# A change to a kernel

A Trainium2 kernel in Tile for eight cores. Each change is traced through the code before it is run; then its result is given, and at the end why.

## The inputs

From the reference program:

~~~python
kernel_name = 'mk_xattn_ffn_d1_seqx_r8_2f834d'
~~~

The reference program's inputs, by name, type and shape, before any split over the cores:

~~~text
x: bfloat16 [32, 128, 128]
ctx_1024: bfloat16 [32, 128, 128]
L0_xattn_wq_w: bfloat16 [16, 128, 8]
L0_xattn_wq_b: bfloat16 [16, 8]
L0_xattn_wk_w: bfloat16 [16, 128, 8]
L0_xattn_wk_b: bfloat16 [16, 8]
L0_xattn_wv_w: bfloat16 [16, 128, 8]
L0_xattn_wv_b: bfloat16 [16, 8]
L0_xattn_wo_w: bfloat16 [128, 128]
L0_xattn_wo_b: bfloat16 [128]
L0_ffn_norm_w: bfloat16 [128]
L0_ffn_w1: bfloat16 [512, 128]
L0_ffn_w3: bfloat16 [512, 128]
L0_ffn_w2: bfloat16 [128, 512]
L0_ffn_gate_w: bfloat16 [8, 128]
L0_ffn_a1: bfloat16 [8, 16, 128]
L0_ffn_b1: bfloat16 [8, 512, 16]
L0_ffn_a3: bfloat16 [8, 16, 128]
L0_ffn_b3: bfloat16 [8, 512, 16]
L0_ffn_a2: bfloat16 [8, 16, 512]
L0_ffn_b2: bfloat16 [8, 128, 16]
~~~

## The kernel

This version passes the check below.

~~~python
from contextlib import ExitStack
import concourse.bass as bass
from concourse import libnrt, mybir
BF = mybir.dt.bfloat16
F16 = mybir.dt.float16
F32 = mybir.dt.float32
I32 = mybir.dt.int32
U32 = mybir.dt.uint32
ALU = mybir.AluOpType
ACT = mybir.ActivationFunctionType
AX = mybir.AxisListType
GS = 256.0
CORES = ("core_a", "core_b", "hbm")
def input_shard_spec():
    return {
        "x": (CORES, None, None),
        "ctx_1024": (CORES, None, None),
    }
def kernel(tc, ins, outs):
    nc = tc.nc
    out = outs[0]
    I = {k: v[:] for k, v in ins.items()}
    PS = bass.MemoryType.PSUM
    V, S, T, P = nc.vector, nc.scalar, nc.tensor, nc.gpsimd
    with (
        tc.tile_pool(name="sb", bufs=1) as sb,
        tc.tile_pool(name="ps", bufs=7, space=PS) as ps,
        tc.tile_pool(name="acc", bufs=1, space=PS) as acc,
        ExitStack() as stack,
    ):
        def st(shape, dt, name):
            return sb.tile(shape, dt, name=name)
        def pt(shape, dt, name):
            return ps.tile(shape, dt, name=name, tag="r")
        def mm(o, lhsT, rhs, first=True):
            T.matmul(o, lhsT=lhsT, rhs=rhs, start=first, stop=True, skip_group_check=not first)
        def dma(eng, name, shape, src, dst=None):
            t = st(shape, BF, name)
            eng.dma_start(out=t[:] if dst is None else dst(t[:]), in_=src)
            return t
        every = st([128, 8, 2, 256], BF, "every")
        oview = out[:].rearrange("b s d -> (b s) d").rearrange("(r g p i) d -> g p r (i d)", r=8, g=2, i=2)
        with tc.manual_schedule():
            consts = constants(nc, I, st, dma)
            tcc = stack.enter_context(tc.collective(replica_groups=[list(range(8))], shared_outs=[every[:]], sems=2))
            mine = body(nc, I, st, pt, mm, dma, acc, sb, consts)
            for arm in tc.SwitchCoreId([mybir.EngineType.Pool, mybir.EngineType.SP], n=256):
                r = arm.logical % 8
                phys = [libnrt.logical_to_physical_core_id(arm.logical - r + k, arm.node_id_4) for k in range(8)]
                if r:
                    pa = libnrt.PhysicalAddress.from_phys(phys[0], node_id=arm.node_id_4)
                    for g in range(2):
                        tcc.remote_dma(
                            every[:, r, g],
                            mine[g][:],
                            remote_sem=tcc.sems[g],
                            pid=pa.pnc,
                            routing_id=pa.rid,
                            dma_engine_mask=libnrt.get_dma_mask_from_physical(arm.pa.phys, phys[0]),
                        )
                else:
                    tcc.wait_entry_barrier(synchronizes=[every[:]])
                    total = sum(bin(libnrt.get_dma_mask_from_physical(phys[k], phys[0])).count("1") for k in range(1, 8))
                    for g in range(2):
                        nc.sync.dma_start(out=oview[g][:, 0], in_=mine[g][:])
                        tcc.wait_inc(tcc.sems[g], total, acquire=[every[:]])
                        nc.sync.dma_start(out=oview[g][:, 1:8], in_=every[:, 1:8, g])
def constants(nc, I, st, dma):
    V, S, T, P = nc.vector, nc.scalar, nc.tensor, nc.gpsimd
    SP = nc.sync
    pair = "(g p i) d -> p g (i d)"
    flat = lambda t: t.rearrange("p g i d -> p g (i d)")
    S.preload_act_table_set("natural_log_exp_and_others")
    xs = dma(SP, "xs", [128, 2, 2, 128], I["x"].rearrange("b s d -> (b s) d").rearrange(pair, g=2, i=2), flat)
    ctx = dma(S, "ctx", [128, 2, 2, 128], I["ctx_1024"].rearrange("b s d -> (b s) d").rearrange(pair, g=2, i=2), flat)
    wn = st([48, 1024], BF, "wn")
    SP.dma_start(out=wn[0:16], in_=I["L0_xattn_wk_w"].rearrange("h d k -> h (d k)"))
    P.dma_start(out=wn[16:32], in_=I["L0_xattn_wv_w"].rearrange("h d k -> h (d k)"))
    P.dma_start(out=wn[32:48], in_=I["L0_xattn_wq_w"].rearrange("h d k -> h (d k)"))
    warm = st([128, 512], BF, "warm")
    V.memset(warm[:], 0.0)
    row0 = st([128, 128], BF, "row0")
    V.memset(row0[:], 0.0)
    V.memset(row0[0:1], 1.0)
    bkv = st([128, 256], BF, "bkv")
    V.memset(bkv[:], 0.0)
    SP.dma_start(out=bkv[0:1, 0:128], in_=I["L0_xattn_wk_b"].rearrange("h k -> (h k)").unsqueeze(0))
    S.dma_start(out=bkv[0:1, 128:256], in_=I["L0_xattn_wv_b"].rearrange("h k -> (h k)").unsqueeze(0))
    bq = dma(SP, "bq", [128, 1], I["L0_xattn_wq_b"].rearrange("h k -> (h k)").unsqueeze(1))
    sixteenth = st([1, 128], BF, "sixteenth")
    V.memset(sixteenth[:], 1.0 / 16)
    eps1 = st([128, 1], F32, "eps1")
    V.memset(eps1[:], 1e-5)
    eps2 = st([128, 1], F32, "eps2")
    V.memset(eps2[:], 1e-11)
    ident = st([128, 128], BF, "ident")
    P.memset(ident[:], 1.0)
    P.affine_select(out=ident[:], in_=ident[:], pattern=[[-1, 128]], compare_op=ALU.is_equal, fill=0.0, base=0, channel_multiplier=1)
    gmask = st([128, 16, 8], F32, "gmask")
    P.memset(gmask[:], 8.0 ** -0.5 / GS)
    pidx = st([128, 1], I32, "pidx")
    P.iota(pidx[:], pattern=[[0, 1]], base=0, channel_multiplier=1)
    P.affine_select(out=gmask[:], in_=gmask[:], pattern=[[-8, 16], [0, 8]], compare_op=ALU.is_ge, fill=0.0, base=0, channel_multiplier=1)
    P.affine_select(out=gmask[:], in_=gmask[:], pattern=[[8, 16], [0, 8]], compare_op=ALU.is_ge, fill=0.0, base=7, channel_multiplier=-1)
    return xs, ctx, wn, bq, bkv, warm, row0, sixteenth, eps1, eps2, ident, gmask, pidx
def body(nc, I, st, pt, mm, dma, acc, sb, consts):
    V, S, T, P = nc.vector, nc.scalar, nc.tensor, nc.gpsimd
    SP = nc.sync
    xs, ctx, wn, bq, bkv, warm, row0, sixteenth, eps1, eps2, ident, gmask, pidx = consts
    def fill(n, cols=512, p=None):
        if n == 0:
            return
        p = pt([128, 512], F32, "warm_p") if p is None else p
        for _ in range(n):
            mm(p[:, 0:cols], warm[:, 0:128], warm[:, 0:cols])
    fill(5)
    fill(1, 256)
    ecr = lambda t: t.rearrange("p e c r -> p e (c r)")
    dpc = lambda t: t.rearrange("d p c -> d (p c)")
    b1n = dma(SP, "b1n", [128, 8, 4, 16], I["L0_ffn_b1"].rearrange("e (p c) r -> p e (c r)", c=4), ecr)
    b3n = dma(SP, "b3n", [128, 8, 4, 16], I["L0_ffn_b3"].rearrange("e (p c) r -> p e (c r)", c=4), ecr)
    w2n = dma(P, "w2n", [128, 128, 4], I["L0_ffn_w2"], dpc)
    a2n = dma(P, "a2n", [128, 128, 4], I["L0_ffn_a2"].rearrange("e r f -> (e r) f"), dpc)
    w1n = dma(SP, "w1n", [128, 4, 128], I["L0_ffn_w1"].rearrange("(p c) d -> p c d", c=4))
    w3n = dma(SP, "w3n", [128, 4, 128], I["L0_ffn_w3"].rearrange("(p c) d -> p c d", c=4))
    gaten = dma(SP, "gaten", [8, 128], I["L0_ffn_gate_w"])
    normw = dma(SP, "normw", [128, 1], I["L0_ffn_norm_w"].unsqueeze(1))
    won = dma(SP, "won", [128, 128], I["L0_xattn_wo_w"])
    bo = dma(SP, "bo", [1, 128], I["L0_xattn_wo_b"].unsqueeze(0))
    a1n = dma(SP, "a1n", [128, 128], I["L0_ffn_a1"].rearrange("e r d -> (e r) d"))
    a3n = dma(SP, "a3n", [128, 128], I["L0_ffn_a3"].rearrange("e r d -> (e r) d"))
    b1c = st([128, 4, 8, 16], BF, "b1c")
    P.tensor_copy(b1c[:], b1n[:].rearrange("p e c r -> p c e r"))
    block1 = st([128, 128], F16, "block1")
    P.tensor_scalar(out=block1[:], in0=gmask[:].rearrange("p h k -> p (h k)"), scalar1=0.0, scalar2=None, op0=ALU.is_gt)
    b3c = st([128, 4, 8, 16], BF, "b3c")
    P.tensor_copy(b3c[:], b3n[:].rearrange("p e c r -> p c e r"))
    b2n = dma(P, "b2n", [128, 8, 16], I["L0_ffn_b2"].rearrange("e d r -> d e r"))
    normf = st([128, 1], F32, "normf")
    P.tensor_copy(normf[:], normw[:])
    def norm_stats(src, name, between=None):
        stats = st([128, 2, 6], F32, name + "_st")
        mv = st([128, 2, 2], F32, name + "_mv")
        for b in range(2):
            V.bn_stats(out=stats[:, b], in_=src[:, b])
            if b == 0 and between is not None:
                between()
        for b in range(2):
            V.bn_aggr(out=mv[:, b], in_=stats[:, b])
        return mv
    def inv_std(mv, scale, bias, name):
        rs = st([128, 2], F32, name + "_rs")
        inv_std_ln(rs, mv, scale, bias)
        return inv_std_exp(rs)
    def inv_std_exp(rs):
        S.activation(rs[:], rs[:], ACT.Exp, scale=-0.5)
        return rs
    def inv_std_ln(rs, mv, scale, bias):
        S.activation(rs[:], mv[:, :, 1], ACT.Ln, scale=scale, bias=bias[:])
    def norm_one(dst, src, mv, rs, b):
        V.tensor_scalar(out=dst[:, b], in0=src[:, b], scalar1=mv[:, b, 0:1], scalar2=rs[:, b : b + 1], op0=ALU.subtract, op1=ALU.mult)
    def norm_apply(src, mv, rs, name):
        dst = st([128, 2, 128], F16, name)
        for b in range(2):
            norm_one(dst, src, mv, rs, b)
        return dst
    gm = gmask[:].rearrange("p h k -> p (h k)")
    Y0 = acc.tile([128, 2, 2, 128], F32, name="Y0")
    epart = st([128, 1], F32, "epart")
    mva = norm_stats(xs[:, 0], "ln1_0")
    mvb = norm_stats(xs[:, 1], "ln1_1")
    ctxT = st([128, 4, 128], BF, "ctxT")
    def ctx_mm(g):
        p = pt([128, 2, 128], BF, "ctx_p")
        for i in range(2):
            T.transpose(p[:, i], ctx[:, g, i], ident[:])
        return p
    ctx_p0 = ctx_mm(0)
    ctx_p1 = ctx_mm(1)
    wqkv_p = pt([128, 8, 48], BF, "wqkv_p")
    for k in range(8):
        T.transpose(wqkv_p[:, k], wn[:].rearrange("h (d k) -> h d k", k=8)[:, :, k], ident[0:48, 0:48])
    rsa = inv_std(mva, 1.0, eps1, "ln1_0")
    rsb = st([128, 2], F32, "ln1_1_rs")
    inv_std_ln(rsb, mvb, 1.0, eps1)
    S.copy(ctxT[:, 2:4], ctx_p1[:])
    V.tensor_copy(ctxT[:, 0:2], ctx_p0[:])
    y0 = norm_apply(xs[:, 0], mva, rsa, "y0")
    ident16 = st([128, 128], F16, "ident16")
    V.tensor_copy(ident16[:], ident[:])
    negid = st([128, 128], F16, "negid")
    V.tensor_scalar(out=negid[:], in0=ident[:], scalar1=-1.0 / GS, scalar2=None, op0=ALU.mult)
    center = st([128, 128], F16, "center")
    V.tensor_scalar(out=center[:], in0=ident[:], scalar1=-1.0 / 128, scalar2=None, op0=ALU.add)
    wqkv = st([128, 48, 8], BF, "wqkv")
    S.copy(wqkv[:, 0:32], wqkv_p[:, :, 0:32].rearrange("p k h -> p h k"))
    inv_std_exp(rsb)
    V.tensor_copy(wqkv[:, 32:48], wqkv_p[:, :, 32:48].rearrange("p k h -> p h k"))
    y1 = norm_apply(xs[:, 1], mvb, rsb, "y1")
    wkv2 = wqkv[:, 0:32].rearrange("p h k -> p (h k)")
    wq2 = wqkv[:, 32:48].rearrange("p h k -> p (h k)")
    kv = [st([128, 2, 256], F16, "kv%d" % g) for g in range(2)]
    kv_p = [None, None]
    yT = [st([128, 256], F16, "yT%d" % g) for g in range(2)]
    qT = [st([128, 128, 2], F16, "qT%d" % g) for g in range(2)]
    q_p = [None, None]
    def kv_bias(g):
        kv_p[g] = [pt([128, 256], F32, "kv_p") for _ in range(2)]
        for i in range(2):
            mm(kv_p[g][i][:], row0[:], bkv[:])
    def kv_mm(g):
        for i in range(2):
            mm(kv_p[g][i][:], ctxT[:, 2 * g + i], wkv2, False)
    def kv_evac(g):
        S.copy(kv[g][:, 0], kv_p[g][0][:])
        (V.tensor_copy if g == 0 else S.copy)(kv[g][:, 1], kv_p[g][1][:])
    def yT_mm(g, y):
        p = pt([128, 2, 128], F16, "yT_p")
        for i in range(2):
            T.transpose(p[:, i], y[:, i], ident16[:])
        return p
    def yT_evac(g, p):
        (S.copy if g == 0 else V.tensor_copy)(yT[g][:], p[:].rearrange("p i s -> p (i s)"))
    def q_mm(g):
        q_p[g] = pt([128, 2, 128], F32, "q_p")
        mm(q_p[g][:].rearrange("p i s -> p (i s)"), wq2, yT[g][:])
    def q_evac(g):
        S.activation(qT[g][:].rearrange("p s i -> p i s"), q_p[g][:], ACT.Identity, bias=bq[:])
    G = [st([128, 2, 128], F16, "G%d" % g) for g in range(2)]
    def g_mm(g, b):
        p = pt([128, 128], F32, "g_p")
        h = slice(64 * b, 64 * b + 64)
        for i in range(2):
            mm(p[:], kv[g][h, i, 0:128], kv[g][h, i, 128:256], i == 0)
        V.tensor_tensor(out=G[g][:, b], in0=p[:], in1=gm, op=ALU.mult)
    kv_bias(0)
    kv_mm(0)
    yT_p0 = yT_mm(0, y0)
    kv_evac(0)
    yT_evac(0, yT_p0)
    kv_bias(1)
    g_mm(0, 0)
    g_mm(0, 1)
    q_mm(0)
    q_evac(0)
    yT_p1 = yT_mm(1, y1)
    yT_evac(1, yT_p1)
    kv_mm(1)
    kv_evac(1)
    Y = [[Y0[:, 0], Y0[:, 1]], [None, None]]
    woT = st([128, 128], F16, "woT")
    gateT = st([128, 8], F16, "gateT")
    gateN = st([128, 8], F16, "gateN")
    a13T = st([128, 2, 128], BF, "a13T")
    b2T = st([128, 128], BF, "b2T")
    w13T = st([128, 2, 4, 128], BF, "w13T")
    b13T = st([128, 2, 4, 128], BF, "b13T")
    w2T = st([128, 4, 128], BF, "w2T")
    a2T = st([128, 4, 128], BF, "a2T")
    def logits(g):
        p = pt([128, 2, 128], F32, "l_p")
        q = qT[g][:].rearrange("p s i -> p (s i)")
        for b in range(2):
            mm(p[:, b], q[:, 128 * b : 128 * b + 128], G[g][:, b], b == 0)
        return p[:].rearrange("p b (h k) -> p (b h) k", k=8)
    def sub_max(g, l3):
        mx = st([128, 32], F32, "mx%d" % g)
        V.tensor_reduce(out=mx[:], in_=l3, axis=AX.X, op=ALU.max)
        d = st([128, 2, 128], F16, "d%d" % g)
        V.tensor_tensor(out=d[:].rearrange("p b (h k) -> p (b h) k", k=8), in0=l3, in1=mx[:].unsqueeze(2).broadcast_to([128, 32, 8]), op=ALU.subtract)
        return d
    def softmax_exp(g, d, p=None):
        p = pt([128, 2, 128], F32, "dT_p") if p is None else p
        for b in range(2):
            mm(p[:, b], d[:, b], ident16[:], b == 0)
        exT = st([128, 256], F16, "exT%d" % g)
        S.activation(exT[:], p[:].rearrange("p b s -> p (b s)"), ACT.Exp, scale=GS)
        return p, exT
    def softmax_den(e):
        den = pt([128, 256], F32, "den")
        mm(den[:], block1[:], e[1][:])
        return den
    def softmax_ln(g, den):
        lnd = st([128, 256], F16, "lnd%d" % g)
        S.activation(lnd[:], den[:], ACT.Ln)
        return lnd
    def softmax_norm(g, e, lnd):
        pf = e[0][:].rearrange("p b s -> p (b s)")
        mm(pf, negid[:], lnd[:], False)
        prT = st([128, 128, 2], F16, "prT%d" % g)
        S.activation(prT[:].rearrange("p s i -> p (s i)"), pf, ACT.Exp, scale=GS)
        return prT
    def base_x(g, j):
        mm(Y[g][j].rearrange("p i d -> p (i d)"), ident[:], xs[:, g].rearrange("p i d -> p (i d)"), g == 1 or j == 0)
    def attn_out(g, prT, j):
        for i in range(2):
            mm(Y[g][j][:, i], prT[:, :, i], woT[:], False)
    def transpose_t(g, t):
        p = pt([128, 2, 128], F16, "tT_p")
        for i in range(2):
            T.transpose(p[:, i], t[:, i], ident16[:])
        return st([128, 2, 128], F16, "tT%d" % g), p
    def evac_t(tp, i):
        V.tensor_scalar(out=tp[0][:, i], in0=tp[1][:, i], scalar1=normf[:], scalar2=None, op0=ALU.mult)
    def evac_t_act(tp):
        S.activation(tp[0][:], tp[1][:], ACT.Copy, scale=normf[:])
    def neg_mean(mv, rs):
        nm = st([128, 2], F32, "nm")
        V.scalar_tensor_tensor(out=nm[:], in0=mv[:, :, 0], scalar=-1.0, in1=rs[:], op0=ALU.mult, op1=ALU.mult)
        return nm
    def norm_apply_act(src, rs, nm, name):
        dst = st([128, 2, 128], F16, name)
        for b in range(2):
            S.activation(dst[:, b], src[:, b], ACT.Identity, scale=rs[:, b : b + 1], bias=nm[:, b : b + 1])
        return dst
    def gate_mm(g, tT, gl=None):
        gl = pt([128, 2, 8], F32, "gl_p") if gl is None else gl
        for i in range(2):
            mm(gl[:, i], tT[:, i * 128 : i * 128 + 128], gateT[:], i == 0)
        return gl
    def gate(g, gl):
        m8 = st([128, 2, 8], F32, "m8_%d" % g)
        i8 = st([128, 2, 8], U32, "i8_%d" % g)
        for i in range(2):
            V.max(out=m8[:, i], in_=gl[:, i])
        for i in range(2):
            V.max_index(out=i8[:, i], in_max=m8[:, i], in_values=gl[:, i])
        ib = st([128, 2, 2], BF, "ib%d" % g)
        V.tensor_copy(ib[:], i8[:, :, 0:2].rearrange("p i j -> p j i"))
        return m8, ib
    def mask_mm(ib, j, p=None):
        p = pt([128, 2, 128], BF, "ibc")[:] if p is None else p
        for i in range(2):
            T.transpose(p[:, i], ib[:, j, i : i + 1].broadcast_to([128, 128]), ident[:])
        return p
    M = [st([128, 2, 256], BF, "M%d" % g) for g in range(2)]
    D = [st([128, 256], BF, "D%d" % g) for g in range(2)]
    um = [st([128, 2, 2, 256], BF, "um%d" % g) for g in range(2)]
    def mask(g, p):
        V.tensor_scalar(out=M[g][:, 0], in0=p, scalar1=epart[:], scalar2=None, op0=ALU.is_equal)
    def mask_diff(g, p):
        V.scalar_tensor_tensor(out=D[g][:], in0=p, scalar=epart[:], in1=M[g][:, 0], op0=ALU.is_equal, op1=ALU.subtract)
    def mask_second(g):
        P.tensor_tensor(out=M[g][:, 1], in0=D[g][:], in1=M[g][:, 0], op=ALU.add)
    def lora_mm(g, tT):
        u_p = pt([128, 2, 256], F32, "u_p")
        for a in range(2):
            mm(u_p[:, a], a13T[:, a], tT, a == 0)
        return u_p
    def lora_evac(g, u_p):
        u = st([128, 2, 256], BF, "u%d" % g)
        S.copy(u[:], u_p[:])
        return u
    def lora_mask(g, u, j):
        m = M[g][:, 0] if j == 0 else D[g][:]
        if g == 0 or j == 0:
            V.tensor_tensor(out=um[g][:, j], in0=u[:], in1=m.unsqueeze(1).broadcast_to([128, 2, 256]), op=ALU.mult)
        else:
            for a in range(2):
                P.tensor_tensor(out=um[g][:, j, a], in0=u[:, a], in1=m, op=ALU.mult)
    wts = [None, None]
    def slot_diff(m8, rs, g):
        dm = st([128, 2], F32, "dm%d" % g)
        P.tensor_tensor(out=dm[:], in0=m8[:, :, 0], in1=m8[:, :, 1], op=ALU.subtract)
        P.tensor_tensor(out=dm[:], in0=dm[:], in1=rs[:], op=ALU.mult)
        return dm
    def slot_weights(g, dm):
        th = st([128, 2], F32, "th%d" % g)
        S.activation(th[:], dm[:], ACT.Tanh, scale=0.5)
        w = st([128, 2, 2], F32, "wts%d" % g)
        P.tensor_scalar(out=w[:, 0], in0=th[:], scalar1=0.5, scalar2=0.5, op0=ALU.mult, op1=ALU.add)
        P.tensor_scalar(out=w[:, 1], in0=th[:], scalar1=-0.5, scalar2=0.5, op0=ALU.mult, op1=ALU.add)
        wts[g] = w
    def eight(p, f0, f1):
        for c in range(4):
            T.transpose(p[:, c], f0(c), ident[:])
        for c in range(4):
            T.transpose(p[:, 4 + c], f1(c), ident[:])
    def inv_std_steps(mv, name):
        h = st([128, 2], F32, name + "_h")
        w = st([128, 2], F32, name + "_rs")
        a = st([128, 2], F32, name + "_a")
        c = (1.0 + 1e-6) / 2
        steps = [
            lambda: V.tensor_scalar(out=h[:], in0=mv[:, :, 1], scalar1=c, scalar2=0.5e-11, op0=ALU.mult, op1=ALU.add),
            lambda: V.tensor_scalar(out=w[:].bitcast(I32), in0=h[:].bitcast(I32), scalar1=-0.5, scalar2=float(0x5F3759DF - 0x400000), op0=ALU.mult, op1=ALU.add),
        ] + [
            lambda: V.tensor_tensor(out=a[:], in0=w[:], in1=w[:], op=ALU.mult),
            lambda: V.tensor_tensor(out=a[:], in0=a[:], in1=h[:], op=ALU.mult),
            lambda: V.scalar_tensor_tensor(out=w[:], in0=a[:], scalar=-1.5, in1=w[:], op0=ALU.add, op1=ALU.mult),
        ] * 2
        it = iter(steps)
        return w, lambda: next(it)()
    def residual16(g):
        y = st([128, 2, 128], F16, "res%d" % g)
        S.copy(y[:], Y[g][0])
        return y
    w13_p = Y0[:].rearrange("p j i d -> p (j i d)").bitcast(BF).rearrange("p (c f) -> p c f", c=8)
    w13f = w13T[:].rearrange("p a c f -> p (a c) f")
    b13f = b13T[:].rearrange("p a c f -> p (a c) f")
    for c in range(4):
        T.transpose(w13_p[:, c], w1n[:, c], ident[:])
    L0 = logits(0)
    d0 = sub_max(0, L0)
    q_mm(1)
    q_evac(1)
    for c in range(4):
        T.transpose(w13_p[:, 4 + c], w3n[:, c], ident[:])
    g_mm(1, 0)
    g_mm(1, 1)
    w2_p = pt([128, 8, 128], BF, "wt4")
    eight(w2_p, lambda c: w2n[:, :, c], lambda c: a2n[:, :, c])
    S.copy(w13f[:, 0:4], w13_p[:, 0:4])
    V.tensor_scalar(out=pidx[:], in0=pidx[:], scalar1=4, scalar2=None, op0=ALU.logical_shift_right)
    V.tensor_copy(epart[:], pidx[:])
    e0 = softmax_exp(0, d0)
    L1 = logits(1)
    V.tensor_copy(w13f[:, 4:8], w13_p[:, 4:8])
    d1 = sub_max(1, L1)
    wtm = pt([128, 512], F32, "wtm")
    wt1 = wtm[:, 0:256].bitcast(BF).rearrange("p (a f) -> p a f", a=4)
    wo_p = wtm[:, 256:384]
    gc_p = wtm[:, 384:392]
    den0 = softmax_den(e0)
    S.copy(a2T[:], w2_p[:, 4:8])
    ln0 = softmax_ln(0, den0)
    V.tensor_copy(w2T[:], w2_p[:, 0:4])
    T.transpose(wt1[:, 0], a1n[:], ident[:])
    T.transpose(wt1[:, 1], a3n[:], ident[:])
    T.transpose(wt1[:, 2, 0:8], gaten[:], ident[0:8, 0:8])
    mm(wo_p, won[:], ident[:])
    mm(wo_p, sixteenth[:], bo[:], False)
    base_x(0, 0)
    S.copy(woT[:], wo_p)
    S.activation(gateN[:], wt1[:, 2, 0:8], ACT.Copy, scale=normf[:])
    b13_p = pt([128, 8, 128], BF, "wt3")
    dT1_p = pt([128, 2, 128], F32, "dT_p")
    pr0 = softmax_norm(0, e0, ln0)
    for b in range(2):
        mm(dT1_p[:, b], d1[:, b], ident16[:], b == 0)
    exT1 = st([128, 256], F16, "exT1")
    S.activation(exT1[:], dT1_p[:].rearrange("p b s -> p (b s)"), ACT.Exp, scale=GS)
    e1 = (dT1_p, exT1)
    for c in range(4):
        T.transpose(b13_p[:, c], b1c[:, c].rearrange("p e r -> p (e r)"), ident[:])
    rT0_p = pt([128, 2, 128], F16, "rT_p")
    V.tensor_copy(b13f[:, 0:4], b13_p[:, 0:4])
    attn_out(0, pr0, 0)
    xa_p = pt([128, 2, 128], F32, "xa_p")
    mm(xa_p[:].rearrange("p i d -> p (i d)"), ident[:], xs[:, 0].rearrange("p i d -> p (i d)"))
    for i in range(2):
        mm(xa_p[:, i], pr0[:, :, i], woT[:], False)
    den1 = softmax_den(e1)
    res0 = residual16(0)
    mm(gc_p, center[:], gateN[:])
    for c in range(4):
        T.transpose(b13_p[:, 4 + c], b3c[:, c].rearrange("p e r -> p (e r)"), ident[:])
    S.copy(gateT[:], gc_p)
    ln1 = softmax_ln(1, den1)
    Y[1][0] = pt([128, 2, 128], F32, "xb_p")[:]
    base_x(1, 0)
    mv0 = st([128, 2, 2], F32, "mv0")
    st0 = st([128, 2, 6], F32, "st0")
    V.bn_stats(out=st0[:, 0], in_=xa_p[:, 0])
    V.bn_stats(out=st0[:, 1], in_=xa_p[:, 1])
    for b in range(2):
        V.bn_aggr(out=mv0[:, b], in_=st0[:, b])
    rT0 = st([128, 256], F16, "rT0")
    for i in range(2):
        T.transpose(rT0_p[:, i], res0[:, i], ident16[:])
    V.tensor_copy(rT0[:], rT0_p[:].rearrange("p i s -> p (i s)"))
    V.tensor_copy(b13f[:, 4:8], b13_p[:, 4:8])
    b2_p = pt([128, 128], BF, "b2_p")
    T.transpose(b2_p[:], b2n[:].rearrange("p e r -> p (e r)"), ident[:])
    rs0 = inv_std(mv0, 1.0 + 1e-6, eps2, "ln2_0")
    pr1 = softmax_norm(1, e1, ln1)
    gl0 = gate_mm(0, rT0)
    fill(3, 256, xa_p[:].rearrange("p i d -> p (i d)"))
    S.activation(a13T[:], wt1[:, 0:2], ACT.Copy, scale=2.0)
    attn_out(1, pr1, 0)
    S.activation(b2T[:], b2_p[:], ACT.Copy, scale=2.0)
    res1 = residual16(1)
    S.preload_act_table_set("silu_and_others")
    t0 = norm_apply(res0, mv0, rs0, "t0")
    m80, ib0 = gate(0, gl0)
    tp0 = transpose_t(0, t0)
    tT0 = tp0[0][:].rearrange("p i s -> p (i s)")
    V.tensor_scalar(out=tp0[0][:], in0=tp0[1][:], scalar1=normf[:], scalar2=None, op0=ALU.mult)
    st1 = st([128, 2, 6], F32, "st1")
    V.bn_stats(out=st1[:, 0], in_=res1[:, 0])
    fill(2, 256, xa_p[:].rearrange("p i d -> p (i d)"))
    ibc00 = mask_mm(ib0, 0)
    ibc01 = mask_mm(ib0, 1)
    mask(0, ibc00[:].rearrange("p i s -> p (i s)"))
    V.bn_stats(out=st1[:, 1], in_=res1[:, 1])
    u0_p = lora_mm(0, tT0)
    dm0 = slot_diff(m80, rs0, 0)
    mv1 = st([128, 2, 2], F32, "mv1")
    tTs = [tT0, None]
    vm = [st([128, 2, 256], BF, "vm%d" % g) for g in range(2)]
    mine = [st([128, 256], BF, "mine%d" % g) for g in range(2)]
    hs, avs, vps, z = {}, {}, {}, {}
    def A(k, j):
        h = hs[k]
        s = sb.tile([128, 256], BF, name="silu", bufs=4)
        S.activation(s[:], h[:, 0], ACT.Silu)
        av = sb.tile([128, 256], BF, name="av", bufs=6)
        V.tensor_tensor(out=av[:], in0=s[:], in1=h[:, 1], op=ALU.mult)
        avs[k, j] = av
    def HB(k):
        g, c = divmod(k, 4)
        if k not in hs:
            hs[k] = pt([128, 2, 256], F32, "h_p")
        for a in range(2):
            mm(hs[k][:, a], w13T[:, a, c], tTs[g], a == 0)
    def H(k, j):
        g, c = divmod(k, 4)
        for a in range(2):
            mm(hs[k][:, a], b13T[:, a, c], um[g][:, j, a], False)
    def O(k, j):
        g, c = divmod(k, 4)
        if k == 0 and j == 0:
            vps[g] = pt([128, 2, 256], F32, "vps")
            vps[g, 0], vps[g, 1] = vps[g][:, 0], vps[g][:, 1]
        av = avs.pop((k, j))
        mm(vps[g, j], a2T[:, c], av[:], c == 0 and (j == 0 or g == 1))
        for i in range(2):
            mm(Y[g][j][:, i], av[:, i * 128 : i * 128 + 128], w2T[:, c], False)
    def lora_out(g, j=None):
        if j is None:
            V.tensor_tensor(out=vm[g][:], in0=vps[g][:], in1=M[g][:], op=ALU.mult)
        else:
            V.tensor_tensor(out=vm[g][:, j], in0=vps[g, j], in1=M[g][:, j], op=ALU.mult)
    def B2(g, j):
        for i in range(2):
            mm(Y[g][j][:, i], vm[g][:, j, i * 128 : i * 128 + 128], b2T[:], False)
    def scale0(g):
        for i in range(2):
            z[g, i] = st([128, 128], F32, "z%d%d" % (g, i))
            S.activation(z[g, i][:], Y[g][0][:, i], ACT.Copy, scale=wts[g][:, 0, i : i + 1])
    def final(g, i):
        V.scalar_tensor_tensor(out=mine[g][:, i * 128 : i * 128 + 128], in0=Y[g][1][:, i], scalar=wts[g][:, 1, i : i + 1], in1=z[g, i][:], op0=ALU.mult, op1=ALU.add)
    HB(0)
    HB(1)
    hs[2] = pt([128, 2, 256], F32, "h_p")
    misc = pt([128, 512], F32, "misc")
    rT1_p = misc[:, 0:128].bitcast(F16).rearrange("p (i s) -> p i s", i=2)
    ibc1_p = misc[:, 128:384].bitcast(BF).rearrange("p (j s) -> p j s", j=2)
    gl1_p = misc[:, 384:400].rearrange("p (i e) -> p i e", i=2)
    hs[3] = pt([128, 2, 256], F32, "h_p")
    for i in range(2):
        T.transpose(rT1_p[:, i], res1[:, i], ident16[:])
    for a in range(2):
        V.tensor_tensor(out=um[0][:, 0, a], in0=u0_p[:, a], in1=M[0][:, 0], op=ALU.mult)
    V.bn_aggr(out=mv1[:, 0], in_=st1[:, 0])
    V.bn_aggr(out=mv1[:, 1], in_=st1[:, 1])
    mask_diff(0, ibc01[:].rearrange("p i s -> p (i s)"))
    rs1, newton = inv_std_steps(mv1, "ln2_1")
    newton()
    rT1 = st([128, 256], F16, "rT1")
    S.copy(rT1[:], rT1_p.rearrange("p i s -> p (i s)"))
    u0 = lora_evac(0, u0_p)
    for a in range(2):
        P.tensor_tensor(out=um[0][:, 1, a], in0=u0[:, a], in1=D[0][:], op=ALU.mult)
    base_x(0, 1)
    attn_out(0, pr0, 1)
    gl1 = gate_mm(1, rT1, gl1_p)
    H(0, 0)
    H(1, 0)
    for _ in range(5):
        newton()
    A(0, 0)
    for _ in range(2):
        newton()
    t1 = norm_apply(res1, mv1, rs1, "t1")
    HB(2)
    H(2, 0)
    A(1, 0)
    HB(3)
    H(3, 0)
    A(2, 0)
    for i in range(2):
        T.transpose(rT1_p[:, i], t1[:, i], ident16[:])
    m81, ib1 = gate(1, gl1)
    O(0, 0)
    A(3, 0)
    tT1 = st([128, 256], F16, "tT1")
    tTs[1] = tT1[:]
    S.activation(tT1[:], rT1_p.rearrange("p i s -> p (i s)"), ACT.Copy, scale=normf[:])
    dm1 = slot_diff(m81, rs1, 1)
    O(1, 0)
    for j in range(2):
        mask_mm(ib1, j, ibc1_p[:, j].rearrange("p (i s) -> p i s", i=2))
    mask(1, ibc1_p[:, 0])
    O(2, 0)
    u1_p = lora_mm(1, tTs[1])
    u1 = lora_evac(1, u1_p)
    mask_diff(1, ibc1_p[:, 1])
    H(0, 1)
    O(3, 0)
    A(0, 1)
    lora_mask(1, u1, 0)
    H(1, 1)
    A(1, 1)
    lora_mask(1, u1, 1)
    O(0, 1)
    H(2, 1)
    A(2, 1)
    O(1, 1)
    H(3, 1)
    A(3, 1)
    mask_second(0)
    HB(4)
    H(4, 0)
    A(4, 0)
    O(2, 1)
    HB(5)
    H(5, 0)
    A(5, 0)
    O(3, 1)
    lora_out(0)
    HB(6)
    mask_second(1)
    vps1a = pt([128, 256], F32, "vps")
    vps[1, 0] = vps1a[:]
    Y[1][0] = pt([128, 2, 128], F32, "Y1a")[:]
    base_x(1, 0)
    attn_out(1, pr1, 0)
    H(6, 0)
    slot_weights(0, dm0)
    A(6, 0)
    HB(7)
    H(7, 0)
    A(7, 0)
    Y1b = pt([128, 2, 128], F32, "Y1b")
    Y[1][1] = Y1b[:]
    O(4, 0)
    H(4, 1)
    B2(0, 0)
    B2(0, 1)
    A(4, 1)
    O(5, 0)
    H(5, 1)
    scale0(0)
    slot_weights(1, dm1)
    base_x(1, 1)
    attn_out(1, pr1, 1)
    O(6, 0)
    H(6, 1)
    A(5, 1)
    final(0, 0)
    A(6, 1)
    final(0, 1)
    vps1b = pt([128, 256], F32, "vps")
    vps[1, 1] = vps1b[:]
    O(7, 0)
    H(7, 1)
    A(7, 1)
    O(4, 1)
    O(5, 1)
    lora_out(1, 0)
    O(6, 1)
    O(7, 1)
    lora_out(1, 1)
    B2(1, 0)
    scale0(1)
    B2(1, 1)
    final(1, 0)
    final(1, 1)
    return mine
~~~

## The check

Each version is built for the chip and then run in the instruction-level simulator with its race detector on. The run must end, and the outputs must be finite and agree with the reference within bounds. A version can fail by a data race, a semaphore race, a deadlock, NaN or inf, wrong values, a read of memory that it has not written, or a refusal by the build. The simulator fills memory that was never written with NaN and refuses most reads of bytes that still belong to an earlier tile. Tile gives a tile its slot at its first write; tiles of one tag take their slots in the order in which the code first writes them, while other ready work may be reordered; a deadlock over slots is found when the kernel is built.

## Change 1, to the kernel above

~~~diff
--- before.py
+++ after.py
@@ -358,19 +358,6 @@
         else:
             for a in range(2):
                 P.tensor_tensor(out=um[g][:, j, a], in0=u[:, a], in1=m, op=ALU.mult)
-    wts = [None, None]
-    def slot_diff(m8, rs, g):
-        dm = st([128, 2], F32, "dm%d" % g)
-        P.tensor_tensor(out=dm[:], in0=m8[:, :, 0], in1=m8[:, :, 1], op=ALU.subtract)
-        P.tensor_tensor(out=dm[:], in0=dm[:], in1=rs[:], op=ALU.mult)
-        return dm
-    def slot_weights(g, dm):
-        th = st([128, 2], F32, "th%d" % g)
-        S.activation(th[:], dm[:], ACT.Tanh, scale=0.5)
-        w = st([128, 2, 2], F32, "wts%d" % g)
-        P.tensor_scalar(out=w[:, 0], in0=th[:], scalar1=0.5, scalar2=0.5, op0=ALU.mult, op1=ALU.add)
-        P.tensor_scalar(out=w[:, 1], in0=th[:], scalar1=-0.5, scalar2=0.5, op0=ALU.mult, op1=ALU.add)
-        wts[g] = w
     def eight(p, f0, f1):
         for c in range(4):
             T.transpose(p[:, c], f0(c), ident[:])
@@ -488,42 +475,101 @@
     V.tensor_scalar(out=tp0[0][:], in0=tp0[1][:], scalar1=normf[:], scalar2=None, op0=ALU.mult)
     st1 = st([128, 2, 6], F32, "st1")
     V.bn_stats(out=st1[:, 0], in_=res1[:, 0])
-    fill(2, 256, xa_p[:].rearrange("p i d -> p (i d)"))
     ibc00 = mask_mm(ib0, 0)
     ibc01 = mask_mm(ib0, 1)
-    mask(0, ibc00[:].rearrange("p i s -> p (i s)"))
-    V.bn_stats(out=st1[:, 1], in_=res1[:, 1])
-    u0_p = lora_mm(0, tT0)
-    dm0 = slot_diff(m80, rs0, 0)
+    st1 = st([128, 2, 6], F32, "st1")
     mv1 = st([128, 2, 2], F32, "mv1")
-    tTs = [tT0, None]
+    rs1, newton = inv_std_steps(mv1, "ln2_1")
+    t1 = st([128, 2, 128], F16, "t1")
+    rT1 = st([128, 256], F16, "rT1")
+    tT1 = st([128, 256], F16, "tT1")
+    tTs = [tT0, tT1[:]]
+    us = [st([128, 2, 256], BF, "u%d" % g) for g in range(2)]
+    m81 = st([128, 2, 8], F32, "m8_1")
+    i81 = st([128, 2, 8], U32, "i8_1")
+    ib1 = st([128, 2, 2], BF, "ib1")
+    m8s, rss = [m80, m81], [rs0, rs1]
+    dms = [st([128, 2], F32, "dm%d" % g) for g in range(2)]
+    ths = [st([128, 2], F32, "th%d" % g) for g in range(2)]
+    wts = [st([128, 2, 2], F32, "wts%d" % g) for g in range(2)]
     vm = [st([128, 2, 256], BF, "vm%d" % g) for g in range(2)]
     mine = [st([128, 256], BF, "mine%d" % g) for g in range(2)]
-    hs, avs, vps, z = {}, {}, {}, {}
-    def A(k, j):
-        h = hs[k]
-        s = sb.tile([128, 256], BF, name="silu", bufs=4)
-        S.activation(s[:], h[:, 0], ACT.Silu)
-        av = sb.tile([128, 256], BF, name="av", bufs=6)
-        V.tensor_tensor(out=av[:], in0=s[:], in1=h[:, 1], op=ALU.mult)
-        avs[k, j] = av
+    hs, ss, avs, vps, z, up, small = {}, {}, {}, {}, {}, {}, {}
+    def stats1(b):
+        V.bn_stats(out=st1[:, b], in_=res1[:, b])
+    def aggr1(b):
+        V.bn_aggr(out=mv1[:, b], in_=st1[:, b])
+    def rT1_mm():
+        misc = pt([128, 512], F32, "misc")
+        small["rT"] = misc[:, 0:128].bitcast(F16).rearrange("p (i s) -> p i s", i=2)
+        small["ibc"] = misc[:, 128:384].bitcast(BF).rearrange("p (j s) -> p j s", j=2)
+        small["gl"] = misc[:, 384:400].rearrange("p (i e) -> p i e", i=2)
+        for i in range(2):
+            T.transpose(small["rT"][:, i], res1[:, i], ident16[:])
+    def rT1_evac():
+        S.copy(rT1[:], small["rT"].rearrange("p i s -> p (i s)"))
+    def gl1_mm():
+        gate_mm(1, rT1, small["gl"])
+    def gate1_max(i):
+        V.max(out=m81[:, i], in_=small["gl"][:, i])
+    def gate1_index(i):
+        V.max_index(out=i81[:, i], in_max=m81[:, i], in_values=small["gl"][:, i])
+    def gate1_cast():
+        V.tensor_copy(ib1[:], i81[:, :, 0:2].rearrange("p i j -> p j i"))
+    def ibc1_mm():
+        for j in range(2):
+            mask_mm(ib1, j, small["ibc"][:, j].rearrange("p (i s) -> p i s", i=2))
+    def t1_norm(b):
+        norm_one(t1, res1, mv1, rs1, b)
+    def tT1_mm():
+        small["tT"] = pt([128, 2, 128], F16, "tT_p")
+        for i in range(2):
+            T.transpose(small["tT"][:, i], t1[:, i], ident16[:])
+    def tT1_evac():
+        S.activation(tT1[:], small["tT"][:].rearrange("p i s -> p (i s)"), ACT.Copy, scale=normf[:])
+    def u_mm(g):
+        up[g] = lora_mm(g, tTs[g])
+    def u_evac(g):
+        S.copy(us[g][:], up[g][:])
+    def um_first(a):
+        V.tensor_tensor(out=um[0][:, 0, a], in0=up[0][:, a], in1=M[0][:, 0], op=ALU.mult)
+    def um_one():
+        V.tensor_tensor(out=um[1][:, 0], in0=us[1][:], in1=M[1][:, 0].unsqueeze(1).broadcast_to([128, 2, 256]), op=ALU.mult)
+    def um_diff(g, a):
+        P.tensor_tensor(out=um[g][:, 1, a], in0=us[g][:, a], in1=D[g][:], op=ALU.mult)
+    def second_sum(j):
+        Y[1][j] = pt([128, 2, 128], F32, "Y1")[:]
+        base_x(1, j)
+        attn_out(1, pr1, j)
+    def second_sum0():
+        base_x(0, 1)
+        attn_out(0, pr0, 1)
     def HB(k):
         g, c = divmod(k, 4)
-        if k not in hs:
-            hs[k] = pt([128, 2, 256], F32, "h_p")
+        hs[k] = pt([128, 2, 256], F32, "h_p")
         for a in range(2):
             mm(hs[k][:, a], w13T[:, a, c], tTs[g], a == 0)
     def H(k, j):
         g, c = divmod(k, 4)
         for a in range(2):
             mm(hs[k][:, a], b13T[:, a, c], um[g][:, j, a], False)
+    def SI(k, j):
+        ss[k, j] = sb.tile([128, 256], BF, name="silu", bufs=8)
+        S.activation(ss[k, j][:], hs[k][:, 0], ACT.Silu)
+    def AV(k, j):
+        avs[k, j] = sb.tile([128, 256], BF, name="av", bufs=8)
+        V.tensor_tensor(out=avs[k, j][:], in0=ss.pop((k, j))[:], in1=hs[k][:, 1], op=ALU.mult)
     def O(k, j):
         g, c = divmod(k, 4)
-        if k == 0 and j == 0:
-            vps[g] = pt([128, 2, 256], F32, "vps")
-            vps[g, 0], vps[g, 1] = vps[g][:, 0], vps[g][:, 1]
+        first = (g, j) not in vps
+        if first:
+            v = pt([128, 2, 256] if g == 0 else [128, 256], F32, "vps")
+            if g == 0:
+                vps[g], vps[g, 0], vps[g, 1] = v, v[:, 0], v[:, 1]
+            else:
+                vps[g, j] = v[:]
         av = avs.pop((k, j))
-        mm(vps[g, j], a2T[:, c], av[:], c == 0 and (j == 0 or g == 1))
+        mm(vps[g, j], a2T[:, c], av[:], first)
         for i in range(2):
             mm(Y[g][j][:, i], av[:, i * 128 : i * 128 + 128], w2T[:, c], False)
     def lora_out(g, j=None):
@@ -534,137 +580,155 @@
     def B2(g, j):
         for i in range(2):
             mm(Y[g][j][:, i], vm[g][:, j, i * 128 : i * 128 + 128], b2T[:], False)
-    def scale0(g):
-        for i in range(2):
-            z[g, i] = st([128, 128], F32, "z%d%d" % (g, i))
-            S.activation(z[g, i][:], Y[g][0][:, i], ACT.Copy, scale=wts[g][:, 0, i : i + 1])
+    def slot_diff(g):
+        P.tensor_tensor(out=dms[g][:], in0=m8s[g][:, :, 0], in1=m8s[g][:, :, 1], op=ALU.subtract)
+        P.tensor_tensor(out=dms[g][:], in0=dms[g][:], in1=rss[g][:], op=ALU.mult)
+    def slot_tanh(g):
+        S.activation(ths[g][:], dms[g][:], ACT.Tanh, scale=0.5)
+    def slot_weights(g):
+        P.tensor_scalar(out=wts[g][:, 0], in0=ths[g][:], scalar1=0.5, scalar2=0.5, op0=ALU.mult, op1=ALU.add)
+        P.tensor_scalar(out=wts[g][:, 1], in0=ths[g][:], scalar1=-0.5, scalar2=0.5, op0=ALU.mult, op1=ALU.add)
+    def scale0(g, i):
+        z[g, i] = st([128, 128], F32, "z%d%d" % (g, i))
+        S.activation(z[g, i][:], Y[g][0][:, i], ACT.Copy, scale=wts[g][:, 0, i : i + 1])
     def final(g, i):
         V.scalar_tensor_tensor(out=mine[g][:, i * 128 : i * 128 + 128], in0=Y[g][1][:, i], scalar=wts[g][:, 1, i : i + 1], in1=z[g, i][:], op0=ALU.mult, op1=ALU.add)
+    stats1(0)
+    slot_diff(0)
+    u_mm(0)
+    mask(0, ibc00[:].rearrange("p i s -> p (i s)"))
+    second_sum0()
+    aggr1(0)
+    stats1(1)
+    rT1_mm()
+    um_first(1)
+    HB(1)
+    slot_tanh(0)
+    rT1_evac()
+    HB(3)
+    um_first(0)
+    slot_weights(0)
+    HB(2)
+    aggr1(1)
+    mask_diff(0, ibc01[:].rearrange("p i s -> p (i s)"))
+    u_evac(0)
+    gl1_mm()
+    H(1, 0)
+    newton()
+    H(2, 0)
+    gate1_max(0)
+    gate1_max(1)
+    mask_second(0)
+    newton()
+    SI(1, 0)
+    gate1_index(0)
     HB(0)
-    HB(1)
-    hs[2] = pt([128, 2, 256], F32, "h_p")
-    misc = pt([128, 512], F32, "misc")
-    rT1_p = misc[:, 0:128].bitcast(F16).rearrange("p (i s) -> p i s", i=2)
-    ibc1_p = misc[:, 128:384].bitcast(BF).rearrange("p (j s) -> p j s", j=2)
-    gl1_p = misc[:, 384:400].rearrange("p (i e) -> p i e", i=2)
-    hs[3] = pt([128, 2, 256], F32, "h_p")
-    for i in range(2):
-        T.transpose(rT1_p[:, i], res1[:, i], ident16[:])
-    for a in range(2):
-        V.tensor_tensor(out=um[0][:, 0, a], in0=u0_p[:, a], in1=M[0][:, 0], op=ALU.mult)
-    V.bn_aggr(out=mv1[:, 0], in_=st1[:, 0])
-    V.bn_aggr(out=mv1[:, 1], in_=st1[:, 1])
-    mask_diff(0, ibc01[:].rearrange("p i s -> p (i s)"))
-    rs1, newton = inv_std_steps(mv1, "ln2_1")
+    gate1_index(1)
     newton()
-    rT1 = st([128, 256], F16, "rT1")
-    S.copy(rT1[:], rT1_p.rearrange("p i s -> p (i s)"))
-    u0 = lora_evac(0, u0_p)
-    for a in range(2):
-        P.tensor_tensor(out=um[0][:, 1, a], in0=u0[:, a], in1=D[0][:], op=ALU.mult)
-    base_x(0, 1)
-    attn_out(0, pr0, 1)
-    gl1 = gate_mm(1, rT1, gl1_p)
+    SI(2, 0)
     H(0, 0)
-    H(1, 0)
-    for _ in range(5):
-        newton()
-    A(0, 0)
-    for _ in range(2):
-        newton()
-    t1 = norm_apply(res1, mv1, rs1, "t1")
-    HB(2)
-    H(2, 0)
-    A(1, 0)
-    HB(3)
+    gate1_cast()
+    newton()
+    AV(1, 0)
+    um_diff(0, 0)
+    ibc1_mm()
+    SI(0, 0)
+    newton()
+    second_sum(1)
+    AV(2, 0)
+    O(1, 0)
+    um_diff(0, 1)
+    newton()
+    AV(0, 0)
+    O(2, 0)
+    newton()
     H(3, 0)
-    A(2, 0)
-    for i in range(2):
-        T.transpose(rT1_p[:, i], t1[:, i], ident16[:])
-    m81, ib1 = gate(1, gl1)
+    mask(1, small["ibc"][:, 0])
     O(0, 0)
-    A(3, 0)
-    tT1 = st([128, 256], F16, "tT1")
-    tTs[1] = tT1[:]
-    S.activation(tT1[:], rT1_p.rearrange("p i s -> p (i s)"), ACT.Copy, scale=normf[:])
-    dm1 = slot_diff(m81, rs1, 1)
-    O(1, 0)
-    for j in range(2):
-        mask_mm(ib1, j, ibc1_p[:, j].rearrange("p (i s) -> p i s", i=2))
-    mask(1, ibc1_p[:, 0])
-    O(2, 0)
-    u1_p = lora_mm(1, tTs[1])
-    u1 = lora_evac(1, u1_p)
-    mask_diff(1, ibc1_p[:, 1])
+    newton()
+    mask_diff(1, small["ibc"][:, 1])
+    SI(3, 0)
+    slot_diff(1)
     H(0, 1)
+    H(2, 1)
+    t1_norm(0)
+    mask_second(1)
+    SI(0, 1)
+    AV(3, 0)
+    H(1, 1)
+    slot_tanh(1)
+    second_sum(0)
+    SI(2, 1)
+    AV(0, 1)
     O(3, 0)
-    A(0, 1)
-    lora_mask(1, u1, 0)
-    H(1, 1)
-    A(1, 1)
-    lora_mask(1, u1, 1)
+    slot_weights(1)
+    SI(1, 1)
+    t1_norm(1)
+    H(3, 1)
+    AV(2, 1)
+    tT1_mm()
     O(0, 1)
-    H(2, 1)
-    A(2, 1)
+    AV(1, 1)
+    SI(3, 1)
+    O(2, 1)
+    tT1_evac()
+    AV(3, 1)
     O(1, 1)
-    H(3, 1)
-    A(3, 1)
-    mask_second(0)
+    u_mm(1)
     HB(4)
+    u_evac(1)
+    HB(6)
+    O(3, 1)
+    HB(5)
+    um_one()
+    um_diff(1, 0)
+    HB(7)
+    lora_out(0)
+    H(7, 0)
+    um_diff(1, 1)
     H(4, 0)
-    A(4, 0)
-    O(2, 1)
-    HB(5)
+    SI(7, 0)
+    H(6, 0)
+    SI(4, 0)
+    B2(0, 1)
+    AV(7, 0)
     H(5, 0)
-    A(5, 0)
-    O(3, 1)
-    lora_out(0)
-    HB(6)
-    mask_second(1)
-    vps1a = pt([128, 256], F32, "vps")
-    vps[1, 0] = vps1a[:]
-    Y[1][0] = pt([128, 2, 128], F32, "Y1a")[:]
-    base_x(1, 0)
-    attn_out(1, pr1, 0)
-    H(6, 0)
-    slot_weights(0, dm0)
-    A(6, 0)
-    HB(7)
-    H(7, 0)
-    A(7, 0)
-    Y1b = pt([128, 2, 128], F32, "Y1b")
-    Y[1][1] = Y1b[:]
+    SI(6, 0)
+    B2(0, 0)
+    AV(4, 0)
+    O(7, 0)
+    SI(5, 0)
+    AV(6, 0)
+    H(7, 1)
+    scale0(0, 0)
+    AV(5, 0)
+    scale0(0, 1)
+    H(4, 1)
+    SI(7, 1)
+    H(6, 1)
+    final(0, 1)
+    SI(4, 1)
+    O(5, 0)
+    AV(7, 1)
+    SI(6, 1)
+    H(5, 1)
+    AV(4, 1)
+    O(6, 0)
+    SI(5, 1)
     O(4, 0)
-    H(4, 1)
-    B2(0, 0)
-    B2(0, 1)
-    A(4, 1)
-    O(5, 0)
-    H(5, 1)
-    scale0(0)
-    slot_weights(1, dm1)
-    base_x(1, 1)
-    attn_out(1, pr1, 1)
-    O(6, 0)
-    H(6, 1)
-    A(5, 1)
+    AV(6, 1)
+    O(4, 1)
+    AV(5, 1)
+    O(6, 1)
+    lora_out(1, 0)
+    O(7, 1)
     final(0, 0)
-    A(6, 1)
-    final(0, 1)
-    vps1b = pt([128, 256], F32, "vps")
-    vps[1, 1] = vps1b[:]
-    O(7, 0)
-    H(7, 1)
-    A(7, 1)
-    O(4, 1)
     O(5, 1)
-    lora_out(1, 0)
-    O(6, 1)
-    O(7, 1)
+    B2(1, 0)
     lora_out(1, 1)
-    B2(1, 0)
-    scale0(1)
+    scale0(1, 0)
+    scale0(1, 1)
     B2(1, 1)
+    final(1, 1)
     final(1, 0)
-    final(1, 1)
     return mine
~~~

### Trace

1. The diff, hunk by hunk.
 - Hunk 1 removes the old `wts`, `slot_diff` and `slot_weights`.
 - Hunk 2 drops the `fill(2, 256, xa_p...)`. It declares a second `st1`, preallocates `t1`, `rT1`, `tT1`, `us`, `m81`, `i81`, `ib1`, `dms`, `ths` and `wts`, and wraps group 1's steps in closures. `A` becomes `SI` and `AV`, with tags "silu" and "av" at 8 buffers. `tT1` gets its own PSUM tile "tT_p" instead of reusing `rT1_p`.
 - `O` now picks its first matmul with `first = (g, j) not in vps`.
 - Hunk 3 splits the slot and scale helpers and replaces the whole closing sequence, reordering the k indices (1, 2, 0, 3 and 7, 4, 6, 5).

2. Names. Is any removed helper still called, or any new name read before it exists? `slot_diff(0)` uses `m8s`, `rss` and `dms`, all set above it. `small["gl"]` and `small["ibc"]` are set in `rT1_mm()`, which precedes `gl1_mm()` and `ibc1_mm()`. `up[0]` is set by `u_mm(0)` before `um_first(1)`. `norm_one` stands in `body`. Neither `A` nor `lora_evac` is called any more. This closes.

3. The doubled `st1`. The unchanged line `V.bn_stats(out=st1[:, 0], ...)` writes the first tile; the second tile has the same name in a pool of bufs=1. Is half of the second tile left unwritten? `stats1(0)` and `stats1(1)` bind to the later `st1` and write both halves. `aggr1(0)` follows `stats1(0)`, and `aggr1(1)` follows `stats1(1)`. The first tile has no reader, so its slot is released after its one write. Closed.

4. Newton steps. There are 2 + 3*2 = 8 lambdas. The calls come after `H(1, 0)`, `mask_second(0)`, `gate1_index(1)`, `gate1_cast()`, `SI(0, 0)`, `um_diff(0, 1)`, `O(2, 0)` and `O(0, 0)`: 8. The first follows `aggr1(1)`; the eighth precedes `slot_diff(1)` and `t1_norm(0)`. `rs1` is complete at both readers, and the iterator is not overrun.

5. Hidden accumulators. `D` is the second mask minus the first, so `H(k,1)` alters `hs[k]` in place. Does any `H(k,1)` come before `AV(k,0)`?
 - Group 0: `AV(0,0)` precedes `H(0,1)`, `AV(2,0)` precedes `H(2,1)`, `AV(1,0)` precedes `H(1,1)`, and `AV(3,0)` precedes `H(3,1)`.
 - Group 1: `AV(7,0)` is before `H(7,1)`, `AV(4,0)` before `H(4,1)`, `AV(6,0)` before `H(6,1)`, and `AV(5,0)` before `H(5,1)`.
 Each `SI(k,j)` follows its `H(k,j)`, and each `HB(k)` precedes `H(k,0)`; for k=0, `HB(0)` comes before `H(0, 0)`. Tile turns these read/write pairs into waits.

6. Masks and um. `mask(0)` precedes both `um_first` calls, which precede `H(1, 0)`. `mask_diff(0)` and `u_evac(0)` precede `um_diff(0, 0)`; `um_diff(0, 1)` precedes `H(0, 1)`. In group 1, `mask(1)`, `mask_diff(1)` and `u_evac(1)` precede `um_one()` and both `um_diff(1, a)`; `H(7, 0)` follows `um_one()`, and `H(7, 1)` follows `um_diff(1, 1)`. `mask_second(g)` precedes `lora_out` for both groups. GpSimd operands here (`us`, `D`, `um`, `M`) are SBUF, as the Trainium skill requires, GpSimd having no PSUM access.

7. The start flags. The Trainium skill's PSUM page says the first-matmul flag clears the bits of the whole bank on the 32-partition quadrants the matmul writes, and an unflagged matmul overwrites where bits are clear.
 - `O(1, 0)` allocates the shared `vps[0]` and starts it. It also enters `(0,1)`, so `O(0, 1)` runs unflagged on clear columns and overwrites. No later start hits that bank while `vps[0]` is in use.
 - In group 1, `O(7, 0)` and `O(4, 1)` each start their own tile.
 - `base_x(0, 1)` is unflagged in Y0; the start in `base_x(0, 0)` cleared those columns after the w13 transposes. It overwrites.
 - `base_x(1, j)` starts a fresh bank for each j.
 - In `misc`, `gate_mm` starts after the rT transposes; it clears bits and not data. The ibc transposes come after it, with nothing accumulating across them.
 Closed.

8. PSUM slots: 7 of tag "r", one bank each, plus Y0. Does any first write find seven tiles that still have accessors in later code?
 - Entry: ibc00, ibc01. `u_mm(0)` makes 3; `mask(0)` frees ibc00, leaving 2.
 - misc 3, h1 4, h3 5, h2 6. `mask_diff(0)` frees ibc01 and `u_evac(0)` frees up0, both `um_first` calls being past: 4.
 - `HB(0)` 5, `second_sum(1)` 6, vps at `O(1, 0)` 7: misc, h0 to h3, Y11, vps.
 - `mask_diff(1, ...)` is the last use of misc: 6. `second_sum(0)` comes after it: 7.
 - `AV(0, 1)` ends h0 and `AV(2, 1)` ends h2, both before `tT1_mm()`: 5, then 6.
 - `AV(1, 1)`, `tT1_evac()` and `AV(3, 1)` leave Y11, Y10 and vps: 3.
 - `u_mm(1)` 4, `HB(4)` 5, `u_evac(1)` 4, h6 5, h5 6, h7 7.
 - `lora_out(0)` frees vps: 6. `O(7, 0)` 7.
 - `AV(7, 1)` ends h7 and `AV(4, 1)` ends h4 before `O(4, 1)`: 5, then 6.
 The peak is 7, and every needed release has its accessors earlier in the code.

9. That count assumes a free pool rather than strict rotation; under rotation tT_p would inherit h1, which is live until `AV(1, 1)`. The unchanged code decides. After `wtm` come dT1_p, b13_p, xa_p, den1, xb_p, rT0_p and then b2_p, the seventh. Under rotation b2_p would wait for `wtm`, whose last reader is the `a13T` activation. That sits behind `softmax_norm(1, ...)` on ScalarE, whose matmul follows b2_p on TensorE. The passing code would then deadlock, so rotation is excluded.

10. Do the waits on slots form a cycle between engines? `tT1_mm()` on TensorE waits for `AV(0, 1)` on VectorE, which waits for `SI(0, 1)` and then `H(0, 1)`, earlier on TensorE. `second_sum(0)` waits for `mask_diff(1)`, which waits for `ibc1_mm()`, also earlier. All edges point backwards.

11. SBUF rings. av in flight reaches at most 4 in group 1 (after `AV(4, 1)`: 6,0; 4,0; 7,1; 4,1), under 8. silu is popped at `AV`, and few are open. Growth is 4*512 + 2*512 = 3 KiB.

12. Tail. `lora_out(1, 0)` follows O(7), O(5), O(6) and O(4) at j=0. `lora_out(1, 1)` follows O(4), O(6), O(7) and O(5) at j=1. `scale0(0, i)` follows `B2(0, 0)`, and `final(0, i)` follows `B2(0, 1)`. `scale0(1, i)` follows `B2(1, 0)`, and `final(1, i)` follows `B2(1, 1)`. `slot_weights` precedes all of these. `final` has one PSUM input, `Y`, since `z` is SBUF. Both halves of both `mine` tiles are written.

13. Weighing. No fault was found. The riskiest new access is the first write of tT_p while seven slots are taken nearby; `AV(0, 1)` and `AV(2, 1)` ahead of `tT1_mm()` close it. The forecast is a pass.

Verdict before the run: it passes the check (chance of passing: 90 in 100).

### Result

The version passed the check.

## Why change 1 passed

A near version read memory that it had not written, or went out of bounds:

~~~text
concourse.bass_interp.WorkerFailure: Worker process crashed during simulation: 1 (exit code 1), 2 (exit code 1), 3 (exit code 1), 4 (exit code 1), 5 (exit code 1), 6 (exit code 1), 7 (exit code 1), 8 (exit code 1)
Worker 1 raised RuntimeError: Attempt to read data for sbuf tensor um0_295 (id: 72) accessed memory that's uninitialized
(The other workers' errors are in this exception's `raised`, and on stderr.)
~~~

From that version to this one:

~~~diff
--- before.py
+++ after.py
@@ -594,140 +594,140 @@
     def final(g, i):
         V.scalar_tensor_tensor(out=mine[g][:, i * 128 : i * 128 + 128], in0=Y[g][1][:, i], scalar=wts[g][:, 1, i : i + 1], in1=z[g, i][:], op0=ALU.mult, op1=ALU.add)
-    stats1(1)
+    stats1(0)
     slot_diff(0)
     u_mm(0)
-    stats1(0)
-    aggr1(1)
-    HB(0)
     mask(0, ibc00[:].rearrange("p i s -> p (i s)"))
+    second_sum0()
+    aggr1(0)
+    stats1(1)
     rT1_mm()
-    aggr1(0)
-    HB(3)
     um_first(1)
+    HB(1)
     slot_tanh(0)
     rT1_evac()
-    HB(1)
+    HB(3)
+    um_first(0)
     slot_weights(0)
-    newton()
+    HB(2)
+    aggr1(1)
     mask_diff(0, ibc01[:].rearrange("p i s -> p (i s)"))
     u_evac(0)
+    gl1_mm()
+    H(1, 0)
+    newton()
+    H(2, 0)
+    gate1_max(0)
+    gate1_max(1)
+    mask_second(0)
+    newton()
+    SI(1, 0)
+    gate1_index(0)
+    HB(0)
+    gate1_index(1)
+    newton()
+    SI(2, 0)
     H(0, 0)
-    gl1_mm()
+    gate1_cast()
     newton()
-    H(1, 0)
-    mask_second(0)
+    AV(1, 0)
+    um_diff(0, 0)
+    ibc1_mm()
     SI(0, 0)
     newton()
-    gate1_max(1)
+    second_sum(1)
+    AV(2, 0)
+    O(1, 0)
+    um_diff(0, 1)
+    newton()
+    AV(0, 0)
+    O(2, 0)
+    newton()
     H(3, 0)
-    um_first(0)
-    SI(1, 0)
-    second_sum0()
-    AV(0, 0)
-    SI(3, 0)
-    um_diff(0, 0)
-    second_sum(1)
-    AV(1, 0)
-    HB(2)
-    H(2, 0)
-    AV(3, 0)
-    um_diff(0, 1)
+    mask(1, small["ibc"][:, 0])
     O(0, 0)
     newton()
-    gate1_index(1)
-    SI(2, 0)
-    O(3, 0)
-    newton()
-    gate1_max(0)
-    newton()
-    O(1, 0)
-    gate1_index(0)
-    AV(2, 0)
+    mask_diff(1, small["ibc"][:, 1])
+    SI(3, 0)
+    slot_diff(1)
     H(0, 1)
-    newton()
-    gate1_cast()
-    H(3, 1)
-    newton()
+    H(2, 1)
+    t1_norm(0)
+    mask_second(1)
     SI(0, 1)
-    ibc1_mm()
-    t1_norm(0)
-    slot_diff(1)
-    SI(3, 1)
-    t1_norm(1)
-    H(2, 1)
-    AV(0, 1)
+    AV(3, 0)
     H(1, 1)
     slot_tanh(1)
+    second_sum(0)
     SI(2, 1)
-    O(2, 0)
-    AV(3, 1)
+    AV(0, 1)
+    O(3, 0)
     slot_weights(1)
     SI(1, 1)
+    t1_norm(1)
+    H(3, 1)
+    AV(2, 1)
     tT1_mm()
-    AV(2, 1)
     O(0, 1)
+    AV(1, 1)
+    SI(3, 1)
+    O(2, 1)
     tT1_evac()
-    O(3, 1)
-    AV(1, 1)
-    O(2, 1)
-    mask(1, small["ibc"][:, 0])
+    AV(3, 1)
+    O(1, 1)
     u_mm(1)
-    mask_diff(1, small["ibc"][:, 1])
-    HB(5)
+    HB(4)
     u_evac(1)
     HB(6)
-    mask_second(1)
-    O(1, 1)
-    HB(4)
+    O(3, 1)
+    HB(5)
     um_one()
+    um_diff(1, 0)
     HB(7)
-    um_diff(1, 0)
     lora_out(0)
     H(7, 0)
+    um_diff(1, 1)
+    H(4, 0)
+    SI(7, 0)
     H(6, 0)
-    um_diff(1, 1)
-    SI(7, 0)
-    H(4, 0)
-    SI(6, 0)
+    SI(4, 0)
     B2(0, 1)
     AV(7, 0)
+    H(5, 0)
+    SI(6, 0)
     B2(0, 0)
-    SI(4, 0)
-    H(5, 0)
+    AV(4, 0)
+    O(7, 0)
+    SI(5, 0)
     AV(6, 0)
+    H(7, 1)
     scale0(0, 0)
-    second_sum(0)
-    SI(5, 0)
-    AV(4, 0)
-    H(7, 1)
+    AV(5, 0)
     scale0(0, 1)
+    H(4, 1)
+    SI(7, 1)
     H(6, 1)
-    AV(5, 0)
-    SI(7, 1)
-    H(4, 1)
     final(0, 1)
+    SI(4, 1)
+    O(5, 0)
+    AV(7, 1)
     SI(6, 1)
-    O(7, 0)
-    AV(7, 1)
-    SI(4, 1)
     H(5, 1)
+    AV(4, 1)
+    O(6, 0)
+    SI(5, 1)
+    O(4, 0)
     AV(6, 1)
-    O(4, 0)
-    SI(5, 1)
-    O(6, 0)
-    AV(4, 1)
-    O(7, 1)
+    O(4, 1)
     AV(5, 1)
     O(6, 1)
+    lora_out(1, 0)
+    O(7, 1)
     final(0, 0)
-    O(5, 0)
     O(5, 1)
-    lora_out(1, 0)
-    O(4, 1)
     B2(1, 0)
     lora_out(1, 1)
+    scale0(1, 0)
     scale0(1, 1)
     B2(1, 1)
-    scale0(1, 0)
     final(1, 1)
     final(1, 0)
~~~

The change interleaves group 0's masked LoRA product with TensorE's accumulation. `um[0][:, 0]` is still built in two halves, but now by the separately placed calls `um_first(1)` and `um_first(0)`. Each `H(k, 0)` of group 0 reads both, through `um[g][:, j, a]` for a in 0 and 1.

The version holds because `um_first(0)` stands before `H(1, 0)`, the first such read. Tile then has a writer for each half and makes TensorE wait for it.

The near version lists `um_first(1)`, then `H(0, 0)`, `H(1, 0)` and `H(3, 0)`, and only then `um_first(0)`. Its first `H(0, 0)` therefore reads the a = 0 half with no earlier writer, so there is no dependence to wait on. The message names `um0_295` as uninitialized. It names no instruction, so the a = 0 matmul of `H(0, 0)` is the likely reader. The j = 1 half is not the cause: there both `um_diff(0, 0)` and `um_diff(0, 1)` precede `H(0, 1)`.

The rule comes from the code and the message: Tile orders a read only behind writes already traced, and the simulator refuses most reads of unwritten bytes, this matmul's among them. The earlier kernel kept safe with its `for a in range(2)` loop ahead of `H(0, 0)`.

On a chip. No chip run of this version is shown, and a pass in the simulator leaves that open.

The trace in hindsight. The forecast was right. Step 6 decided it: "`mask(0)` precedes both `um_first` calls, which precede `H(1, 0)`" is exactly the order the near version broke. One count is off, without effect: in the last line of step 8, `AV(6, 1)` also precedes `O(4, 1)` and ends h6, so the count there is 4, then 5, not 5, then 6. Recounted: eight `newton()` calls against eight steps; a PSUM peak of seven slots; at most four `av` tiles open in group 1; 3 KiB more for `silu` and `av`. The pass settles the doubts over `tT_p`'s slot and the shared `vps` bank. Step 13 ranked that slot as the riskiest access, while the near version's run shows trouble at `um[0]`. Step 9's exclusion of rotation was inferred from the passing code.

To carry over. When a reordering splits one tile's producer into separately placed calls for each half, check that every half is written in the code before the first consumer that loops over all halves, since Tile adds no wait for a write that comes later.
